# Prologue reordered around an early fourth x block, query-rank transposes moved partly to the tensor engine, and the output layernorm tail pipelined and split

A Trainium2 kernel in raw Bass for eight cores, reviewed for correctness before it was run.

## The reference

~~~python
import numpy as np
import jax
import jax.numpy as jnp
def _softmax(x, axis=-1):
    return jax.nn.softmax(x, axis=axis)
def _gelu(x):
    return jax.nn.gelu(x, approximate=True)
def _silu(x):
    return jax.nn.silu(x)
def _sigmoid(x):
    return jax.nn.sigmoid(x)
def _layernorm(x, axis=-1, eps=1e-5):
    m = jnp.mean(x, axis=axis, keepdims=True)
    v = jnp.var(x, axis=axis, keepdims=True)
    return (x - m) / jnp.sqrt(v + eps)
def _scatter_add(tgt, idx, src, axis=0):
    return tgt.at[idx].add(src)
def _segment_sum(src, seg, n):
    return jax.ops.segment_sum(src, seg, n)
kernel_name = 'mk_seq_postln_d1_jaxref_2048_d8f579'
def setup_inputs(seed: int = 0):
    np.random.seed(seed)
    _w = jnp.asarray
    def _L0_attn_setup():
        import jax, jax.numpy as jnp
        import numpy as np
        import math
        DIM = 2048
        NH = 16
        Q_RANK = 1536
        KV_RANK = 512
        D_NOPE = 128
        D_ROPE = 64
        D_V = 128
        EPS = 1e-06
        B, S = (2, 2048)
        THETA = 10000.0
        def _rms_norm(x, w):
            return x * jax.lax.rsqrt(jnp.mean(x * x, axis=-1, keepdims=True) + EPS) * w
        def _rope_cos_sin(seq_len, d):
            inv_freq = 1.0 / THETA ** (jnp.arange(0, d, 2, dtype=jnp.float32) / d)
            t = jnp.arange(seq_len, dtype=jnp.float32)
            freqs = jnp.outer(t, inv_freq)
            return (jnp.cos(freqs), jnp.sin(freqs))
        def _apply_rope(x, cos, sin):
            x1 = x[..., 0::2]
            x2 = x[..., 1::2]
            c = cos[None, :, None, :]
            s = sin[None, :, None, :]
            o1 = x1 * c - x2 * s
            o2 = x1 * s + x2 * c
            return jnp.stack([o1, o2], axis=-1).reshape(x.shape)
        if __name__ == '__main__':
            inp = setup_inputs()
            y = jax.jit(reference)(**inp)
            print(y.shape, y.dtype)
        key = jax.random.key(seed)
        ks = jax.random.split(key, 10)
        sd = 0.02
        return {'x': jax.random.normal(ks[0], (B, S, DIM), dtype=jnp.float32), 'wq_down': jax.random.normal(ks[1], (Q_RANK, DIM), dtype=jnp.float32) * sd, 'wq_up': jax.random.normal(ks[2], (NH * D_NOPE, Q_RANK), dtype=jnp.float32) * sd, 'wq_rope': jax.random.normal(ks[3], (NH * D_ROPE, Q_RANK), dtype=jnp.float32) * sd, 'q_norm_w': jnp.ones((Q_RANK,), dtype=jnp.float32), 'wkv_down': jax.random.normal(ks[4], (KV_RANK, DIM), dtype=jnp.float32) * sd, 'kv_norm_w': jnp.ones((KV_RANK,), dtype=jnp.float32), 'wkv_up': jax.random.normal(ks[5], (NH * (D_NOPE + D_V), KV_RANK), dtype=jnp.float32) * sd, 'wk_rope': jax.random.normal(ks[6], (D_ROPE, DIM), dtype=jnp.float32) * sd, 'wo': jax.random.normal(ks[7], (DIM, NH * D_V), dtype=jnp.float32) * sd}
    _L0_attn_in = _L0_attn_setup()
    def _L0_ffn_setup():
        import jax, jax.numpy as jnp
        import numpy as np
        HIDDEN = 2048
        INTER = 8192
        MOE_INTER = 1024
        N_ROUTED = 8
        NUM_LOCAL = 8
        TOP_K = 2
        B, S = (4, 2048)
        def _mlp(x, gw, uw, dw):
            g = x @ gw.T
            u = x @ uw.T
            return g * jax.nn.sigmoid(g) * u @ dw.T
        key = jax.random.key(seed)
        ks = jax.random.split(key, 8)
        std = 0.02
        return {'hidden_states': jax.random.normal(ks[0], (B, S, HIDDEN), jnp.float32), 'router_weight': jax.random.normal(ks[1], (N_ROUTED, HIDDEN), jnp.float32) * std, 'sh_gate': jax.random.normal(ks[2], (INTER, HIDDEN), jnp.float32) * std, 'sh_up': jax.random.normal(ks[3], (INTER, HIDDEN), jnp.float32) * std, 'sh_down': jax.random.normal(ks[4], (HIDDEN, INTER), jnp.float32) * std, 'r_gate': jax.random.normal(ks[5], (MOE_INTER, HIDDEN), jnp.float32) * std, 'r_up': jax.random.normal(ks[6], (MOE_INTER, HIDDEN), jnp.float32) * std, 'r_down': jax.random.normal(ks[7], (HIDDEN, MOE_INTER), jnp.float32) * std}
    _L0_ffn_in = _L0_ffn_setup()
    _d = {
        "L0_attn_x": _L0_attn_in["x"],
        "L0_attn_wq_down": _L0_attn_in["wq_down"],
        "L0_attn_wq_up": _L0_attn_in["wq_up"],
        "L0_attn_wq_rope": _L0_attn_in["wq_rope"],
        "L0_attn_q_norm_w": _L0_attn_in["q_norm_w"],
        "L0_attn_wkv_down": _L0_attn_in["wkv_down"],
        "L0_attn_kv_norm_w": _L0_attn_in["kv_norm_w"],
        "L0_attn_wkv_up": _L0_attn_in["wkv_up"],
        "L0_attn_wk_rope": _L0_attn_in["wk_rope"],
        "L0_attn_wo": _L0_attn_in["wo"],
        "L0_ffn_router_weight": _L0_ffn_in["router_weight"],
        "L0_ffn_sh_gate": _L0_ffn_in["sh_gate"],
        "L0_ffn_sh_up": _L0_ffn_in["sh_up"],
        "L0_ffn_sh_down": _L0_ffn_in["sh_down"],
        "L0_ffn_r_gate": _L0_ffn_in["r_gate"],
        "L0_ffn_r_up": _L0_ffn_in["r_up"],
        "L0_ffn_r_down": _L0_ffn_in["r_down"],
    }
    _x0 = _d["L0_attn_x"]
    _d["L0_attn_x"] = jax.random.normal(jax.random.fold_in(jax.random.key(seed), 1), (2, 4096, 2048), dtype=_x0.dtype)
    del _x0
    return _d
def reference(L0_attn_x, L0_attn_wq_down, L0_attn_wq_up, L0_attn_wq_rope, L0_attn_q_norm_w, L0_attn_wkv_down, L0_attn_kv_norm_w, L0_attn_wkv_up, L0_attn_wk_rope, L0_attn_wo, L0_ffn_router_weight, L0_ffn_sh_gate, L0_ffn_sh_up, L0_ffn_sh_down, L0_ffn_r_gate, L0_ffn_r_up, L0_ffn_r_down):
    def _L0_attn_ref(x, wq_down, wq_up, wq_rope, q_norm_w, wkv_down, kv_norm_w, wkv_up, wk_rope, wo):
        import jax, jax.numpy as jnp
        import numpy as np
        import math
        DIM = 2048
        NH = 16
        Q_RANK = 1536
        KV_RANK = 512
        D_NOPE = 128
        D_ROPE = 64
        D_V = 128
        EPS = 1e-06
        B, S = (2, 2048)
        THETA = 10000.0
        def _rms_norm(x, w):
            return x * jax.lax.rsqrt(jnp.mean(x * x, axis=-1, keepdims=True) + EPS) * w
        def _rope_cos_sin(seq_len, d):
            inv_freq = 1.0 / THETA ** (jnp.arange(0, d, 2, dtype=jnp.float32) / d)
            t = jnp.arange(seq_len, dtype=jnp.float32)
            freqs = jnp.outer(t, inv_freq)
            return (jnp.cos(freqs), jnp.sin(freqs))
        def _apply_rope(x, cos, sin):
            x1 = x[..., 0::2]
            x2 = x[..., 1::2]
            c = cos[None, :, None, :]
            s = sin[None, :, None, :]
            o1 = x1 * c - x2 * s
            o2 = x1 * s + x2 * c
            return jnp.stack([o1, o2], axis=-1).reshape(x.shape)
        if __name__ == '__main__':
            inp = setup_inputs()
            y = jax.jit(reference)(**inp)
            print(y.shape, y.dtype)
        bs, seq_len, _ = x.shape
        q_c = _rms_norm(x @ wq_down.T, q_norm_w)
        q_nope = (q_c @ wq_up.T).reshape(bs, seq_len, NH, D_NOPE)
        q_pe = (q_c @ wq_rope.T).reshape(bs, seq_len, NH, D_ROPE)
        kv_c = _rms_norm(x @ wkv_down.T, kv_norm_w)
        kv_up = (kv_c @ wkv_up.T).reshape(bs, seq_len, NH, D_NOPE + D_V)
        k_nope = kv_up[..., :D_NOPE]
        v = kv_up[..., D_NOPE:]
        k_rope_shared = (x @ wk_rope.T).reshape(bs, seq_len, 1, D_ROPE)
        cos, sin = _rope_cos_sin(seq_len, D_ROPE)
        q_pe = _apply_rope(q_pe, cos, sin)
        k_rope_shared = _apply_rope(k_rope_shared, cos, sin)
        k_rope = jnp.broadcast_to(k_rope_shared, (bs, seq_len, NH, D_ROPE))
        q = jnp.concatenate([q_nope, q_pe], axis=-1)
        k = jnp.concatenate([k_nope, k_rope], axis=-1)
        scale = 1.0 / math.sqrt(D_NOPE + D_ROPE)
        scores = jnp.einsum('bqhd,bkhd->bhqk', q, k) * scale
        causal = jnp.tril(jnp.ones((seq_len, seq_len), dtype=bool))
        scores = jnp.where(causal[None, None], scores, -jnp.inf)
        probs = jax.nn.softmax(scores.astype(jnp.float32), axis=-1).astype(q.dtype)
        out = jnp.einsum('bhqk,bkhd->bqhd', probs, v)
        out = out.reshape(bs, seq_len, NH * D_V)
        return out @ wo.T
    def _L0_ffn_ref(hidden_states, router_weight, sh_gate, sh_up, sh_down, r_gate, r_up, r_down):
        import jax, jax.numpy as jnp
        import numpy as np
        HIDDEN = 2048
        INTER = 8192
        MOE_INTER = 1024
        N_ROUTED = 8
        NUM_LOCAL = 8
        TOP_K = 2
        B, S = (4, 2048)
        def _mlp(x, gw, uw, dw):
            g = x @ gw.T
            u = x @ uw.T
            return g * jax.nn.sigmoid(g) * u @ dw.T
        Bsz, Seq, H = hidden_states.shape
        x = hidden_states.reshape(-1, H)
        logits = x.astype(jnp.float32) @ router_weight.astype(jnp.float32).T
        topk_vals, topk_idx = jax.lax.top_k(logits, TOP_K)
        topk_w = jax.nn.softmax(topk_vals, axis=-1)
        slot_mask = (topk_idx < NUM_LOCAL).astype(topk_w.dtype)
        comb_w = jnp.sum(topk_w * slot_mask, axis=-1).astype(x.dtype)
        shared = _mlp(x, sh_gate, sh_up, sh_down)
        routed = _mlp(x, r_gate, r_up, r_down) * comb_w[:, None]
        return (shared + routed).reshape(Bsz, Seq, H)
    x = L0_attn_x
    x = _layernorm(x + _L0_attn_ref(x, L0_attn_wq_down, L0_attn_wq_up, L0_attn_wq_rope, L0_attn_q_norm_w, L0_attn_wkv_down, L0_attn_kv_norm_w, L0_attn_wkv_up, L0_attn_wk_rope, L0_attn_wo), axis=-1)
    x = _layernorm(x + _L0_ffn_ref(x, L0_ffn_router_weight, L0_ffn_sh_gate, L0_ffn_sh_up, L0_ffn_sh_down, L0_ffn_r_gate, L0_ffn_r_up, L0_ffn_r_down), axis=-1)
    return x
~~~

## The kernel before

This version passed the check below.

Parts that the change does not touch are left out, as marked.

~~~python
import numpy as np
import ml_dtypes
from contextlib import ExitStack
import concourse.bass as bass
import concourse.mybir as mybir
from concourse.bass_utils import run_bass_kernel_spmd
F32 = mybir.dt.float32
BF16 = mybir.dt.bfloat16
AX = mybir.AxisListType.X
AF = mybir.ActivationFunctionType
ALU = mybir.AluOpType
NH, DN, DR, DV = 16, 128, 64, 128
QR, KVR, D = 1536, 512, 2048
S = 4096
TOK = 1024
EPS_RMS, EPS_LN = 1e-6, 1e-5
SCALE = float(1.0 / np.sqrt(DN + DR))
PI = float(np.pi)
LN1E4 = float(np.log(10000.0))
NDC = D // 128
NRC = QR // 128
NKC = KVR // 128
NGI = 72
NGR = NGI // 8
class Sem:
    __slots__ = ("h", "n")
    def __init__(self, nc, st, name):
        self.h = st.enter_context(nc.semaphore(name))
# ... lines 29 to 35 left out
class Tokens:
    def __init__(self, nc, st):
        self.nc, self.st = nc, st
        self.held = {}
    def counter(self, name):
        return Sem(self.nc, self.st, name)
    def done(self, sem_, inst, k=1):
        sem_.inc(inst, k)
        return (sem_, sem_.n)
    def need(self, eng, *tokens):
        for tok in tokens:
            if tok is None:
                continue
            key = (id(eng), id(tok[0]))
            if self.held.get(key, 0) < tok[1]:
                self.held[key] = tok[1]
                eng.wait_ge(tok[0].h, tok[1])
def emit_pro(nc, tk, at, PS, kvc, kr, xb, wkd, wqd, wqu, wqr, knw, qnw, pos, cmk,
# ... lines 54 to 56 left out
    NB, NT = S // 512, S // 128
    X = [at(f"X{i}", [128, NDC * 512], BF16, 40 + 16 * i) for i in range(3)]
    WKD = at("WKD", [128, NDC * 576], BF16, 88)
    WQD = at("WQD", [128, 3 * NDC * 512], BF16, 106)
    qcT = at("qcT", [128, NRC * TOK], BF16, 154)
    wbk = at("wbk", [128, KVR], F32, 178)
    wbq = at("wbq", [128, QR], F32, 180)
    cst = [at(f"cst{i}", [128, KVR], BF16, o) for i, o in
           enumerate((186, 187, 203, 204, 205))]
    kt1 = at("kt1", [128, 256], F32, 188)
    kt2 = at("kt2", [128, 256], F32, 189)
    kst = [at(f"kst{i}", [128, 512], BF16, 190 + i) for i in range(2)]
    CT = at("CT", [128, NT * 32], F32, 192)
    ST = at("ST", [128, NT * 32], F32, 196)
    qsts = {0: at("qst", [128, QR], BF16, 200),
            1: kvc[:, 2048:2048 + QR], 2: kvc[:, S + 2048:S + 2048 + QR]}
    smalls = at("smalls", [128, 224], F32, 206)
    kpos, fi, ifa, ifb, ssk, rk = (smalls[:, 32 * k:32 * k + 32]
                                   for k in range(6))
    ssq, rq = smalls[:, 192:200], smalls[:, 200:208]
    cm = smalls[:, 208:211]
    pidi = at("pidi", [128, 128], F32, 207)
    pidb = at("pidb", [128, 128], BF16, 207.5)
    ang, tbo, tbf = (at(f"tb{i}", [128, 1024], F32, 154 + 4 * i)
                     for i in range(3))
    tbk = at("tbk", [128, 1024], mybir.dt.int32, 166)
    c_pe, c_act, c_dve, c_pool = (tk.counter(f"p_{e}")
                                  for e in ("pe", "act", "dve", "pool"))
    d_in = [tk.counter(f"d_in{i}") for i in range(3)]
    d_wk = [tk.counter(f"d_wkd{i}") for i in range(4)]
    d_x0 = [tk.counter(f"d_x0{i}") for i in range(4)]
    d_x = [tk.counter(f"d_x{i}") for i in range(3)]
    d_wq = [tk.counter(f"d_wq{i}") for i in range(3)]
    d_ct = [tk.counter(f"d_ct{i}") for i in range(len(cst))]
    d_kt = [tk.counter(f"d_kt{i}") for i in range(2)]
    d_qt = tk.counter("d_qt")
    d_wr = [tk.counter(f"d_wr{i}") for i in range(2)]
    d_wu = [tk.counter(f"d_wu{i}") for i in range(4)]
    d_rt = [tk.counter(f"d_rt{i}") for i in range(8)]
    d_rs = tk.counter("d_rs")
    d_qs = [tk.counter(f"d_qs{i}") for i in range(4)]
    def pe(inst):
        return done(c_pe, inst)
    def act(inst):
        return done(c_act, inst)
    def dve(inst):
        return done(c_dve, inst)
    def pool(inst):
        return done(c_pool, inst)
    def bank(b, a=0, w=512):
        return PS[:, b * 512 + a:b * 512 + a + w]
    done(d_in[0], syn.dma_start(cm, cmk), 16)
    pos_in = done(d_in[0], syn.dma_start(kpos, pos), 16)
    wk_in, x0_in, x_in, wq_in = [], [], {}, []
    def load_x(kb, *after):
        need(gps, *after)
        x_in[kb] = done(d_x[kb % 3], gps.dma_start(
            X[kb % 3][:].rearrange("p (c t) -> p c t", c=NDC),
            xb[kb].rearrange("c p t -> p c t")), 16)
    def load_wq(s, *after):
        need(gps, *after)
        wq_in.append(done(d_wq[s], gps.dma_start(
            WQD[:, s * 8192:(s + 1) * 8192].rearrange("p (c r) -> p c r",
                                                      c=NDC),
            wqd[s].rearrange("c p r -> p c r")), 16))
    t = pool(gps.iota(fi, [[1, 32]], channel_multiplier=0,
                      allow_small_or_imprecise_dtypes=True))
    need(gps, t)
    id_in = pool(gps.iota(pidi[:], [[1, 128]], channel_multiplier=-1,
                          allow_small_or_imprecise_dtypes=True))
    for i in range(2):
        zero_in = pool(gps.memset(kst[i][:], 0.0))
    for c in range(4):
        if c > 1:
            need(gps, x0_in[c - 2])
        wk_in.append(done(d_wk[c], gps.dma_start(
            WKD[:, c * 2304:(c + 1) * 2304].rearrange("p (c r) -> p c r", c=4),
            wkd[4 * c:4 * c + 4].rearrange("c p r -> p c r")), 16))
        x0_in.append(done(d_x0[c], gps.dma_start(
            X[0][:, c * 2048:(c + 1) * 2048].rearrange("p (c t) -> p c t",
                                                       c=4),
            xb[0, 4 * c:4 * c + 4].rearrange("c p t -> p c t")), 16))
    need(syn, x0_in[0])
    wbk_in = done(d_in[1], syn.dma_start(
        wbk[:], knw.partition_broadcast(128)), 16)
    load_x(1, x0_in[2])
    load_x(2, x0_in[3])
    load_wq(0, x_in[1])
    load_wq(1, x_in[2])
    load_wq(2, wq_in[0])
    need(syn, x_in[1])
    wbq_in = done(d_in[2], syn.dma_start(
        wbq[:], qnw.partition_broadcast(128)), 16)
    need(vec, id_in)
    id_in = dve(vec.tensor_scalar(pidb[:], pidi[:], 0.0, 1.0, ALU.is_equal,
                                  ALU.mult))
    c_hi = float(np.float32(LN1E4 / 32.0))
    c_lo = LN1E4 / 32.0 - c_hi
    need(vec, t)
    dve(vec.tensor_scalar(ifa, fi, -c_hi, 0.0, ALU.mult, ALU.add))
    t = dve(vec.tensor_scalar(ifb, fi, -c_lo, 0.0, ALU.mult, ALU.add))
    need(vec, t)
    t = dve(vec.tensor_tensor(ifa, ifa, ifb, ALU.add))
    need(sca, t)
    t = act(sca.activation(ifb, ifa, AF.Exp))
    need(vec, t, pos_in)
    t = dve(vec.tensor_tensor(
        ang[:].rearrange("p (t f) -> p t f", f=32),
        ifb.unsqueeze(1).to_broadcast([128, NT, 32]),
        kpos.unsqueeze(2).to_broadcast([128, NT, 32]), ALU.mult))
    tab_in = []
    for dst, off in ((ST, 0.0), (CT, PI / 2)):
        need(vec, t)
        t = dve(vec.tensor_scalar(tbo[:], ang[:], off, 0.0, ALU.add, ALU.add))
        need(vec, t)
        t = dve(vec.tensor_scalar(tbf[:], tbo[:], PI, 1.0 / (2 * PI), ALU.add,
                                  ALU.mult))
        need(vec, t)
        t = dve(vec.tensor_copy(tbk[:], tbf[:]))
        need(vec, t)
        t = dve(vec.tensor_copy(tbf[:], tbk[:]))
        need(vec, t)
        t = dve(vec.tensor_scalar(tbf[:], tbf[:], 2 * PI, 0.0, ALU.mult,
                                  ALU.add))
        need(vec, t)
        t = dve(vec.tensor_tensor(dst[:], tbo[:], tbf[:], ALU.subtract))
        need(vec, t)
        t = dve(vec.tensor_scalar(tbf[:], dst[:], PI, 2 * PI, ALU.is_gt,
                                  ALU.mult))
        need(vec, t)
        t = dve(vec.tensor_tensor(dst[:], dst[:], tbf[:], ALU.subtract))
        need(vec, t)
        t = dve(vec.tensor_scalar(tbf[:], dst[:], -PI, 2 * PI, ALU.is_lt,
                                  ALU.mult))
        need(vec, t)
        t = dve(vec.tensor_tensor(dst[:], dst[:], tbf[:], ALU.add))
        need(sca, t)
        tab_in.append(act(sca.activation(dst[:], dst[:], AF.Sin)))
    free = {}
    x_used = {}
    rotated = [None]
    ct_done, kt_done, qt_done = [None] * len(cst), [None] * 2, None
    def kv_mm(kb, i, dc, b, kb_, ko):
        xs = X[kb % 3][:, dc * 512 + i * 128:dc * 512 + i * 128 + 128]
        ten.matmul(bank(b), xs, WKD[:, dc * 576:dc * 576 + 512],
                   start=(dc == 0), stop=(dc == NDC - 1))
        return ten.matmul(bank(kb_, ko, 64), xs,
                          WKD[:, dc * 576 + 512:dc * 576 + 576],
                          start=(dc == 0), stop=(dc == NDC - 1))
    def scale_of(r, ss, n, after):
        need(vec, after)
        t = dve(vec.tensor_scalar(r, ss, 1.0 / n, EPS_RMS, ALU.mult, ALU.add))
        need(sca, t)
        t = act(sca.activation(r, r, AF.Sqrt))
        need(vec, t)
        return dve(vec.reciprocal(r, r))
    to_turn, turned = [], [None]
    def turn_kv():
        n, t = to_turn.pop(0)
        s = n % len(cst)
        need(ten, id_in, t, free.get(7))
        for c in range(NKC):
            mm = ten.matmul(bank(7, c * 128, 128),
                            cst[s][:, c * 128:c * 128 + 128], pidb[:],
                            start=True, stop=True)
        ct_done[s] = pe(mm)
        need(sca, ct_done[s])
        free[7] = turned[0] = act(sca.activation(
            kvc[:].rearrange("p (c t) -> p c t", c=NKC)
            [:, :, n * 128:(n + 1) * 128],
            bank(7).rearrange("p (c t) -> p c t", t=128), AF.Copy))
    def kv_norm(n, b, t):
        s = n % len(cst)
        need(sca, t, ct_done[s])
        t = act(sca.activation(cst[s][:], bank(b), AF.Square,
                               accum_out=ssk[:, n:n + 1]))
        t = scale_of(rk[:, n:n + 1], ssk[:, n:n + 1], KVR, t)
        need(vec, t, wbk_in)
        free[b] = dve(vec.scalar_tensor_tensor(
            cst[s][:], bank(b), rk[:, n:n + 1], wbk[:], ALU.mult, ALU.mult))
        if n < 12:
            to_turn.append((n, free[b]))
            return
        need(syn, free[b])
        ct_done[s] = done(d_ct[s], syn.dma_start(
            kvc[:].rearrange("p (c t) -> p c t", c=NKC)
            [:, :, n * 128:(n + 1) * 128], cst[s][:], transpose=True), 16)
    def rotate(src, n, cs, sn, t1, t2, dst, after):
        s4 = src.rearrange("p n (h f) -> p n h f", h=2)
        need(vec, after, rotated[0], *tab_in)
        dve(vec.tensor_tensor(
            t1.rearrange("p (n h f) -> p n h f", h=2, f=32), s4, cs, ALU.mult))
        u = t2.rearrange("p (n h f) -> p n h f", h=2, f=32)
        dve(vec.tensor_tensor(u[:, :, 0, :], s4[:, :, 1, :], sn, ALU.mult))
        t = dve(vec.tensor_tensor(u[:, :, 1, :], s4[:, :, 0, :], sn,
                                  ALU.mult))
        v = t1.rearrange("p (n h f) -> p n h f", h=2, f=32)
        need(vec, t)
        dve(vec.tensor_tensor(dst[:, :, 0:32], v[:, :, 0, :], u[:, :, 0, :],
                              ALU.subtract))
        rotated[0] = dve(vec.tensor_tensor(
            dst[:, :, 32:64], v[:, :, 1, :], u[:, :, 1, :], ALU.add))
        return t, rotated[0]
    def k_rope(kb, src, after, banks):
        s = kb % 2
        need(vec, kt_done[s], zero_in)
        pad = kst[s][:].rearrange("p (n f) -> p n f", f=128)[:, 1:4, 64:72]
        if kb > 1:
            dve(vec.tensor_scalar(pad[:, :, kb - 2:kb - 1], cm.unsqueeze(2),
                                  0.0, 0.0, ALU.mult, ALU.mult))
        dve(vec.tensor_copy(pad[:, :, kb:kb + 1], cm.unsqueeze(2)))
        c4 = CT[:, kb * 128:kb * 128 + 128].rearrange("p (n f) -> p n f", f=32)
        s4 = ST[:, kb * 128:kb * 128 + 128].rearrange("p (n f) -> p n f", f=32)
        t, t2 = rotate(
            src, 4, c4.unsqueeze(2).to_broadcast([128, 4, 2, 32]), s4,
            kt1[:], kt2[:],
            kst[s][:].rearrange("p (n f) -> p n f", f=128), after)
        for b in banks:
            free[b] = t
        need(syn, t2)
        kt_done[s] = done(d_kt[s], syn.dma_start(
            kr[:, kb * 512:kb * 512 + 512].rearrange("k (b q) -> k b q", b=4),
            kst[s][:].rearrange("q (b k) -> q b k", b=4), transpose=True), 16)
    def q_slab(kb, s, b):
        need(ten, wq_in[s], free.get(b))
        for dc in range(NDC):
            mm = ten.matmul(
                bank(b), X[kb % 3][:, dc * 512:dc * 512 + 128],
                WQD[:, s * 8192 + dc * 512:s * 8192 + dc * 512 + 512],
                start=(dc == 0), stop=(dc == NDC - 1))
        x_used[kb] = pe(mm)
    def q_norm(kb, b):
        nonlocal qt_done
        src = bank(b, 0, QR)
        qst = qsts.get(kb, qsts[0])
        need(sca, x_used[kb], qt_done if kb > 2 else None)
        t = act(sca.activation(qst[:], src, AF.Square,
                               accum_out=ssq[:, kb:kb + 1]))
        t = scale_of(rq[:, kb:kb + 1], ssq[:, kb:kb + 1], QR, t)
        need(vec, t, wbq_in)
        t = dve(vec.scalar_tensor_tensor(
            qst[:], src, rq[:, kb:kb + 1], wbq[:], ALU.mult, ALU.mult))
        free[b] = free[b + 1] = free[b + 2] = t
        need(syn, t)
        qt_done = done(d_qt, syn.dma_start(
            qcT[:].rearrange("p (c t) -> p c t", c=NRC)
            [:, :, kb * 128:(kb + 1) * 128], qst[:], transpose=True), 16)
    def q_down(kb):
        for s in range(3):
            q_slab(kb, s, s)
        q_norm(kb, 0)
    for c in range(4):
        need(ten, wk_in[c], x0_in[c])
        for i in range(4):
            for dc in range(4 * c, 4 * c + 4):
                mm = kv_mm(0, i, dc, i, 4 + i, 0)
            if c == 3:
                kv_norm(i, i, pe(mm))
    t = (c_pe, c_pe.n)
    k_rope(0, PS[:, 2048:4096].rearrange("p (n f) -> p n f", f=512)
           [:, :, 0:64], t, (4, 5, 6, 7))
    def kv_tile(kb, i):
        n = kb * 4 + i
        b, kb_ = 3 + n % 2, 5 + kb % 2
        need(ten, x_in[kb], free.get(b), free.get(kb_) if i == 0 else None)
        for dc in range(NDC):
            mm = kv_mm(kb, i, dc, b, kb_, i * 64)
        t = x_used[kb] = pe(mm)
        kv_norm(n, b, t)
        if i == 3:
            k_rope(kb, bank(kb_, 0, 256).rearrange("p (n f) -> p n f", f=64),
                   t, (kb_,))
    for kb in range(1, 3):
        for i in range(4):
            kv_tile(kb, i)
            turn_kv()
    for s in range(3):
        q_slab(0, s, s)
        if to_turn:
            turn_kv()
        q_slab(1, s, 3 + s)
        if to_turn:
            turn_kv()
    load_x(3, x_used[0])
    load_x(4, x_used[1], x_in[3])
    q_norm(0, 0)
    q_norm(1, 3)
    q_down(2)
    load_x(5, x_used[2], x_in[4])
    for kb in range(3, NB):
        kv_tile(kb, 0)
        q_down(kb)
        for i in range(1, 4):
            kv_tile(kb, i)
        if kb + 3 < NB:
            load_x(kb + 3, x_used[kb])
    kv_in = [*ct_done, *kt_done, turned[0]]
    WR = [at(f"WR{i}", [128, NRC * 512], BF16, o) for i, o in
          enumerate((72, 40))]
    WU = [at(f"WU{i}", [128, NRC * 512], BF16, o) for i, o in
          enumerate((56, 88, 124, 136))]
    qt1 = at("qt1", [128, 1024], F32, 148)
    qt2 = at("qt2", [128, 1024], F32, 52)
    rst = [at(f"rst{i}", [128, 1024], BF16, 100 + 2 * i) for i in range(8)]
    rT = [at(f"rT{i}", [128, 1024], BF16, o) for i, o in
          enumerate((*range(178, 192, 2), 84))]
    qns = [at(f"qns{i}", [128, 512], BF16, 68 + i) for i in range(4)]
    wr_in, wu_in = [], []
    for i in range(2):
        need(gps, x_used[NB - 3 + i])
        wr_in.append(done(d_wr[i], gps.dma_start(
            WR[i][:].rearrange("p (c r) -> p c r", c=NRC),
            wqr[i].rearrange("c p r -> p c r")), 16))
    for g in range(4):
        need(gps, x_used[NB - 1])
        wu_in.append(done(d_wu[g], gps.dma_start(
            WU[g][:].rearrange("p (c r) -> p c r", c=NRC),
            wqu[g].rearrange("c p r -> p c r")), 16))
    rt_done, qs_done = [], [None] * 4
    need(syn, *kv_in)
    for i in range(8):
        b = i % 2 * 2
        need(ten, free.get(b), free.get(b + 1), qt_done, *wr_in)
        for s in range(2):
            for rc in range(NRC):
                mm = ten.matmul(
                    bank(b + s), qcT[:, rc * TOK + i * 128:
                                     rc * TOK + i * 128 + 128],
                    WR[s][:, rc * 512:rc * 512 + 512],
                    start=(rc == 0), stop=(rc == NRC - 1))
        t = pe(mm)
        c1 = CT[:, i * 128:i * 128 + 32].unsqueeze(1)
        s1 = ST[:, i * 128:i * 128 + 32].unsqueeze(1)
        t, t2 = rotate(
            bank(b, 0, 1024).rearrange("p (n f) -> p n f", f=64), 16,
            c1.unsqueeze(2).to_broadcast([128, 16, 2, 32]),
            s1.to_broadcast([128, 16, 32]), qt1[:], qt2[:],
            rst[i][:].rearrange("p (n f) -> p n f", f=64), t)
        free[b] = free[b + 1] = t
        need(syn, t2)
        rt_done.append(done(d_rt[i], syn.dma_start(
            rT[i][:].rearrange("k (b q) -> k b q", b=8),
            rst[i][:].rearrange("q (b k) -> q b k", b=8), transpose=True), 16))
    rope_done = t2
    n = 0
    for h in range(NH):
        for tt in range(2):
            b, u = 4 + n % 4, n % 4
            n += 1
            need(ten, wu_in[h // 4], free.get(b))
            for rc in range(NRC):
                mm = ten.matmul(
                    bank(b), WU[h // 4][:, rc * 512 + h % 4 * 128:
                                        rc * 512 + h % 4 * 128 + 128],
                    qcT[:, rc * TOK + tt * 512:rc * TOK + tt * 512 + 512],
                    start=(rc == 0), stop=(rc == NRC - 1))
            need(sca, pe(mm), qs_done[u])
            free[b] = act(sca.activation(qns[u][:], bank(b), AF.Copy))
            need(syn, free[b])
            qs_done[u] = done(d_qs[u], syn.dma_start(
                qspn[h, :, tt * 512:tt * 512 + 512], qns[u][:]), 16)
            if 4 <= n < 12:
                i = n - 4
                need(syn, rt_done[i])
                rs_done = done(d_rs, syn.dma_start(
                    qspp[:, :, i * 128:(i + 1) * 128].rearrange(
                        "b p q -> p b q"),
                    rT[i][:].rearrange("p (b q) -> p b q", b=8)), 16)
    return {"kv": kv_in, "q": [*qs_done, rs_done, rope_done], "bank": free,
            "x": x_used[NB - 1], "qt": qt_done, "rope": rope_done, "rt": rt_done}
def emit_attn(nc, tk, at, PS, kvc, kr, qspn, qspp, wku, msk, qpad, OH,
              rdy):
    ten, vec, sca, gps, syn = nc.tensor, nc.vector, nc.scalar, nc.gpsimd, nc.sync
    need, done = tk.need, tk.done
    VH = [at(f"VH{i}", [128, S], BF16, 72 + 8 * i) for i in range(3)]
    NKB = 12
    KB = at("KB", [128, NKB * 512], BF16, 104)
    wkg = [at(f"wkgC{i}", [128, NKC * 512], BF16, 116 + 4 * i)
           for i in range(2)]
    PtB = at("PtB", [128, 32 * 512], BF16, 124)
    PtA = at("PtA", [128, 16 * 512], BF16, 156)
    P = [at(f"P{i}", [128, 1024], BF16, o) for i, o in
         enumerate((*range(96, 104, 2), *range(172, 192, 2)))]
    NP = len(P)
    qn = [at(f"qnC{i}", [128, TOK], BF16, 192 + 2 * i) for i in range(2)]
# ... lines 442 to 457 left out
    d_tp = [tk.counter(f"d_tp{t}") for t in range(9)]
    def pe(inst):
        return done(c_pe, inst)
    def act(inst):
        return done(c_act, inst)
    def dve(inst):
# ... lines 464 to 470 left out
    NB = len(blocks)
# ... lines 472 to 504 left out
    def kslot(h, blk):
        n = (h * 8 + 7 - blk) % NKB
        return KB[:, n * 512:(n + 1) * 512]
    def evict(on_act, dst, src, tok):
        if on_act:
            need(sca, tok)
            return act(sca.activation(dst, src, AF.Copy))
        need(vec, tok)
        return dve(vec.tensor_copy(dst, src))
    def k_job(h, j, on_act=True):
        f = fill_bank()
        g, hh, blk = h // 2, h % 2, 7 - j
# ... lines 517 to 526 left out
    def vslot(g, kc):
        return VH[(2 * g + kc // 16) % 3][:, kc % 16 * 256:kc % 16 * 256 + 256]
    def v_job(g, i, on_act=True):
        f = fill_bank()
        need(ten, f_free[f], wk_in[g])
# ... lines 532 to 568 left out
    def s_block(h, b):
# ... lines 570 to 574 left out
        B = PS[:, w3 * 1024:w3 * 1024 + w]
# ... lines 576 to 666 left out
    def turn_pe(n):
        for _ in range(min(n, len(by_pe))):
# ... lines 669 to 675 left out
            B = PS[:, t_bank[k] * 512:t_bank[k] * 512 + 512]
# ... lines 677 to 710 left out
    for h in range(NH):
# ... lines 712 to 732 left out
        for b in range(NB):
# ... lines 734 to 742 left out
            for _, fn, a in now:
                fn(*a)
            held.append(s_block(h, b))
            t, off, w = blocks[b]
            unit += w // 512
            if late and late[0][0] <= h * NB + b:
                finish(*late.pop(0)[1:])
            turn_blocks()
            if b == cols_of[t][-1]:
                late.append((h * NB + b + 2, h, t))
            if b == 3 and h >= 1 and h + 1 < NH:
                load_q(h + 1)
            if last and b in (5, 8, 11, 14):
                yield {"kv_used": wk_used[NH // 2 - 1], "s14": s_end[h - 1],
                       "pt14": pt_in[(h - 1, 1)]}
            if b == 8 and h % 2 == 1 and h // 2 + 2 < NH // 2:
                load_wk(h // 2 + 2)
        for _, fn, a in jobs:
            fn(*a)
        if last:
            exp_block(*held.pop())
            for _, *a in late:
                finish(*a)
# ... lines 766 to 770 left out
    for c in range(8):
        pv_chunk(NH - 1, 5, c)
        turn_pe(2 if c in (2, 4) else 1)
    res["pvb"] = {c: pv_used[(NH - 1, 5, c)] for c in range(8)}
    res["ob"] = o_in[(NH - 1, 5)]
# ... lines 776 to 781 left out
def emit_tail(nc, tk, at, PS, xr, wo_, rw, wgu, wdn, out_, OH, attn):
    ten, vec, sca, gps, syn = nc.tensor, nc.vector, nc.scalar, nc.gpsimd, nc.sync
    need, done = tk.need, tk.done
    NT = TOK // 128
    xs = [at(f"xs{i}", [128, D], F32, o) for i, o in
          enumerate((136, 144, 152, 160, 112, 104, 120, 128))]
    x1T = at("x1T", [128, NDC * TOK], BF16, 168)
    W0 = at("W0", [128, 16384], BF16, 0)
# ... lines 790 to 793 left out
    small = at("small", [128, 448], F32, 202.75)
    names = (("stats", 24), ("mv", 2), ("sdv", 1), ("rst", 1), ("nmr", 1),
             ("lg", 8), ("lgh", 8), ("tmk", 8), ("m1", 1), ("m2", 1),
             ("cmb", 1))
    part, o = {}, 0
    for name, k in names:
        part[name] = small[:, o:o + k * NT]
        o += k * NT
    stats, mv, sdv, rst, nmr, lg, lgh, tmk, m1, m2, cmb = (
        part[name] for name, _ in names)
    pg = [PS[:, 2048 + k * 512:2560 + k * 512] for k in range(2)]
    pu = [PS[:, 3072 + k * 512:3584 + k * 512] for k in range(2)]
    pd = [PS[:, k * 512:(k + 1) * 512] for k in range(4)]
    c_pe, c_act, c_dve = (tk.counter(f"c_{e}") for e in ("pe", "act", "dve"))
    d_xs = [tk.counter(f"d_xs{i}") for i in range(2 * NT)]
    d_wo = [tk.counter(f"d_wo{i}") for i in range(5)]
    d_tr = [tk.counter(f"d_tr{i}") for i in range(2)]
    d_gu = [tk.counter(f"d_gu{i}") for i in range(4)]
    d_wd = [tk.counter(f"d_wd{i}") for i in range(4)]
    d_rw = [tk.counter(f"d_rw{i}") for i in range(2)]
    d_out = tk.counter("d_out")
    def pe(inst):
        return done(c_pe, inst)
    def act(inst):
        return done(c_act, inst)
    def dve(inst):
        return done(c_dve, inst)
    def xtile(i, a=0, b=D):
        return xs[i][:, a:b]
    pd_free = [None] * 4
    n_pd = [0]
    def next_pd():
        k = n_pd[0] % 4
        n_pd[0] += 1
        need(ten, pd_free[k])
        return k
    def row_stats(i, db, after):
        need(vec, after)
        return dve(vec.bn_stats(
            stats[:, i * 24 + db * 6:i * 24 + db * 6 + 6],
            xtile(i, db * 512, db * 512 + 512)))
    def row_norm(i, after):
        need(vec, after)
        t = dve(vec.bn_aggr(mv[:, 2 * i:2 * i + 2],
                            stats[:, i * 24:i * 24 + 24]))
        need(vec, t)
        t = dve(vec.tensor_scalar(sdv[:, i:i + 1], mv[:, 2 * i + 1:2 * i + 2],
                                  1.0, EPS_LN, ALU.mult, ALU.add))
        need(sca, t)
        t = act(sca.activation(sdv[:, i:i + 1], sdv[:, i:i + 1], AF.Sqrt))
        need(vec, t)
        t = dve(vec.reciprocal(rst[:, i:i + 1], sdv[:, i:i + 1]))
        need(vec, t)
        return dve(vec.tensor_scalar(nmr[:, i:i + 1], mv[:, 2 * i:2 * i + 1],
                                     rst[:, i:i + 1], -1.0, ALU.mult, ALU.mult))
    wo_used = [None] * 4
    tr_done = [None] * 2
    x1T_in = [None] * NT
    x1_in = [None] * NT
    x1T3 = x1T[:].rearrange("p (c t) -> p c t", c=NDC)
    def x1_tile(i, after):
        t = row_norm(i, after)
        s = i % 2
        need(vec, tr_done[s])
        t2 = dve(vec.tensor_scalar(stg[s][:], xtile(i), mv[:, 2 * i:2 * i + 1],
                                   rst[:, i:i + 1], ALU.subtract, ALU.mult))
        need(syn, t2)
        tr_done[s] = done(d_tr[s], syn.dma_start(
            x1T3[:, :, i * 128:(i + 1) * 128], stg[s][:], transpose=True), 16)
        x1T_in[i] = tr_done[s]
        need(sca, t, t2)
        x1_in[i] = act(sca.activation(xtile(i), xtile(i), AF.Identity,
                                      bias=nmr[:, i:i + 1],
                                      scale=rst[:, i:i + 1]))
    def wo_slab(db):
        return (W0 if db < 2 else W1)[:, db % 2 * 8192:db % 2 * 8192 + 8192]
    wo_in, xs_in = {}, {}
    def load_wo(db, *after, h0=0, h1=NH, sem_=None):
        need(gps, *after)
        wo_in[db] = done(sem_ or d_wo[db], gps.dma_start(
            wo_slab(db)[:, h0 * 512:h1 * 512].rearrange(
                "p (h c) -> p h c", c=512),
            wo_[db, h0:h1].rearrange("h p c -> p h c")), 16)
    def load_x(eng, half, i, *after):
        need(eng, *after)
        a, b = half * 1024, half * 1024 + 1024
        xs_in[(i, half)] = done(d_xs[2 * i + half], eng.dma_start(
            xtile(i, a, b), xr[i * 128:(i + 1) * 128, a:b]), 16)
    def project_heads(i, db, k, heads):
        for h in heads:
# ... lines 884 to 888 left out
    def add_rows(i, db, k, mm):
        wo_used[db] = t = pe(mm)
        need(vec, t, xs_in[(i, db // 2)])
        xd = xtile(i, db * 512, db * 512 + 512)
        pd_free[k] = dve(vec.tensor_tensor(xd, xd, pd[k], ALU.add))
        t = row_stats(i, db, pd_free[k])
        if db == 3:
# ... lines 896 to 904 left out
    load_wo(0, h0=8, sem_=d_wo[4])
    load_x(sca, 0, 4, a["s15"])
    load_x(sca, 0, 5)
    pd_free[0] = pd_free[1] = a["s_free"][0]
    pd_free[2] = pd_free[3] = a["s_free"][1]
    need(ten, a["o14"], half_in)
    first = [(i, next_pd()) for i in (4, 5, 6, 7)]
    for i, k in first:
        project_heads(i, 0, k, range(8))
        a["turn"](2 if i == 4 else 1)
    a = next(attn)
    load_x(sca, 0, 6, a["pvb"][0])
    load_x(sca, 0, 7, a["pvb"][2])
    load_x(sca, 0, 0, a["pvb"][4])
    load_x(sca, 0, 1, a["pvb"][6])
    load_wo(1)
    need(ten, a["ob"], wo_in[0])
# ... lines 922 to 1021 left out
    N_LG = 128
# ... lines 1023 to 1030 left out
    def logits_part(n):
# ... lines 1032 to 1034 left out
        need(vec, rw_in[half], x1_in[i])
        dst = (lgh if half == 0 else lg)[:, q:q + 1]
        jk = PS[:, (n % 2) * 1024:(n % 2) * 1024 + 1024]
        need(vec, pd_free[2 * (n % 2)], pd_free[2 * (n % 2) + 1])
        t = dve(vec.scalar_tensor_tensor(
            jk, xtile(i, half * 1024, half * 1024 + 1024), 1.0, rwt[half],
            ALU.mult, ALU.mult, accum_out=dst))
        pd_free[2 * (n % 2)] = pd_free[2 * (n % 2) + 1] = t
        rw_used[half] = t
        if i == 7:
            load_rw(r + 2)
    def comb():
        l3 = lg.rearrange("p (i e) -> p i e", e=8)
        t3 = tmk.rearrange("p (i e) -> p i e", e=8)
        need(vec, *rw_used)
        t = dve(vec.tensor_tensor(lg, lg, lgh, ALU.add))
        need(vec, t)
        t = dve(vec.reduce_max(m1, l3, axis=AX))
        need(vec, t)
        t = dve(vec.tensor_tensor(t3, l3, m1.unsqueeze(2).to_broadcast(
            [128, NT, 8]), ALU.subtract))
        need(vec, t)
        t = dve(vec.tensor_scalar(lgh, tmk, 0.0, -1e30, ALU.is_ge,
                                  ALU.mult))
        need(vec, t)
        t = dve(vec.tensor_tensor(tmk, tmk, lgh, ALU.add))
        need(vec, t)
        t = dve(vec.reduce_max(m2, t3, axis=AX))
        need(sca, t)
        t = act(sca.activation(m2, m2, AF.Exp))
        need(vec, t)
        t = dve(vec.tensor_scalar(m1, m2, 1.0, 0.0, ALU.add, ALU.add))
        need(vec, t)
        t = dve(vec.reciprocal(m1, m1))
        need(vec, t)
        t = dve(vec.tensor_tensor(m2, m2, m1, ALU.mult))
        need(vec, t)
        cmb_in = dve(vec.tensor_tensor(cmb, m1, m2, ALU.add))
        need(vec, cmb_in)
    steps = [(gi, tt) for tt in (1, 0) for gi in range(4)]
    steps += [(gi, tt) for gi in range(4, NGI) for tt in (1, 0)]
    n_lg = 0
    for gi, tt in steps:
        gate_up(gi, tt)
        if tt == 0 and gi + 4 < NGI:
            load_gu(gi + 4)
        if tt == 0 and gi < 4:
            load_wd(gi)
        if (gi, tt) == (0, 0):
            load_rw(0)
            load_rw(1)
        for _ in range(5 if tt == 0 and gi > 0 or gi >= 4 else 0):
            if n_lg < N_LG:
                logits_part(n_lg)
                n_lg += 1
        if (gi, tt) == (15, 0):
            while n_lg < N_LG:
                logits_part(n_lg)
                n_lg += 1
            comb()
            down(0)
        if tt == 1 and gi >= 16 and gi % 8 == 0:
            down(gi // 8 - 1)
    g = NGR - 1
    for i in range(NT):
        for db in range(4):
            t = row_stats(i, db, down_block(g, i, db))
        t = row_norm(i, t)
        need(sca, t)
        t = act(sca.activation(xtile(i), xtile(i), AF.Identity,
                               bias=nmr[:, i:i + 1], scale=rst[:, i:i + 1]))
        need(syn, t)
        out_in = done(d_out, syn.dma_start(out_[i * 128:(i + 1) * 128, :],
                                           xtile(i)), 16)
    need(syn, out_in)
def build_nc():
    nc = bass.Bass("TRN2", target_bir_lowering=False)
    def din(name, shape):
        return nc.dram_tensor(name, shape, F32, kind="ExternalInput").ap()
    xb = din("xb", [S // 512, NDC, 128, 512])
    wqd = din("wqd", [3, NDC, 128, 512])
    wqu = din("wqu", [4, NRC, 128, 512])
    wqr = din("wqr", [2, NRC, 128, 512])
    qnw = din("qnw", [1, QR])
    wkd = din("wkd", [NDC, 128, KVR + DR])
    knw = din("knw", [1, KVR])
    wku = din("wku", [KVR, NH * 256])
# ... lines 1122 to 1130 left out
    out_ = nc.dram_tensor("out", [TOK, D], F32, kind="ExternalOutput").ap()
    qspn = nc.dram_tensor("qspn", [NH, 128, TOK], BF16, kind="Internal").ap()
    qspp = nc.dram_tensor("qspp", [NH // 2, 128, TOK], BF16,
                          kind="Internal").ap()
    st = ExitStack()
    with st:
        base0 = -(-nc.sbuf_base // 32) * 32
        def at(name, shape, dt, kb):
            return nc.alloc_sbuf_tensor_at(name, shape, dt,
                                           offset=base0 + int(kb * 1024))
        PS = st.enter_context(nc.psum_tensor("PS", [128, 4096], F32))
        kvc = at("kvc", [128, NKC * S], BF16, 0)
        kr = at("kr", [128, S], BF16, 32)
        OH = at("OH", [128, NH * TOK], BF16, 40)
        tk = Tokens(nc, st)
        rdy = emit_pro(nc, tk, at, PS, kvc, kr, xb, wkd, wqd, wqu, wqr, knw,
                       qnw, pos, cmk, qspn, qspp)
        attn = emit_attn(nc, tk, at, PS, kvc, kr, qspn, qspp, wku, msk, qpad,
                         OH, rdy)
        emit_tail(nc, tk, at, PS, xr, wo_, rw, wgu, wdn, out_, OH, attn)
    return nc
def _halves(n):
# ... lines 1153 to 1172 left out
def kernel(**inp):
# ... lines 1174 to 1204 left out
    for core in range(8):
# ... lines 1206 to 1216 left out
        m["cmk"] = np.tile(np.where(np.array(order[1:]) < j, 0, -1e15).astype(
# ... lines 1218 to 1229 left out
~~~

## The change

The fourth token block is loaded early into the upper half of each `kvc` chunk, so the key/value projection of four blocks runs without waiting for an X slot. The compressed queries of blocks 0 to 3 are transposed on TensorE against the identity `pidb` and copied by ScalarE into `qcT`, while later blocks keep the DMA transpose. In the tail, each row's final normalisation is delayed behind the next row's first down block. The last row is split between ScalarE and VectorE, and its two halves are stored from two queues.

~~~diff
--- before.py
+++ after.py
@@ -67,14 +67,13 @@
     kt2 = at("kt2", [128, 256], F32, 189)
     kst = [at(f"kst{i}", [128, 512], BF16, 190 + i) for i in range(2)]
     CT = at("CT", [128, NT * 32], F32, 192)
     ST = at("ST", [128, NT * 32], F32, 196)
-    qsts = {0: at("qst", [128, QR], BF16, 200),
-            1: kvc[:, 2048:2048 + QR], 2: kvc[:, S + 2048:S + 2048 + QR]}
+    qst, qst2 = (at(f"qst{o}", [128, QR], BF16, o) for o in (200, 36))
     smalls = at("smalls", [128, 224], F32, 206)
     kpos, fi, ifa, ifb, ssk, rk = (smalls[:, 32 * k:32 * k + 32]
                                    for k in range(6))
-    ssq, rq = smalls[:, 192:200], smalls[:, 200:208]
+    ssq, rq = smalls[:, 192:208], smalls[:, 212:220]
     cm = smalls[:, 208:211]
     pidi = at("pidi", [128, 128], F32, 207)
     pidb = at("pidb", [128, 128], BF16, 207.5)
     ang, tbo, tbf = (at(f"tb{i}", [128, 1024], F32, 154 + 4 * i)
@@ -84,9 +83,9 @@
                                   for e in ("pe", "act", "dve", "pool"))
     d_in = [tk.counter(f"d_in{i}") for i in range(3)]
     d_wk = [tk.counter(f"d_wkd{i}") for i in range(4)]
     d_x0 = [tk.counter(f"d_x0{i}") for i in range(4)]
-    d_x = [tk.counter(f"d_x{i}") for i in range(3)]
+    d_x = [tk.counter(f"d_x{i}") for i in range(4)]
     d_wq = [tk.counter(f"d_wq{i}") for i in range(3)]
     d_ct = [tk.counter(f"d_ct{i}") for i in range(len(cst))]
     d_kt = [tk.counter(f"d_kt{i}") for i in range(2)]
     d_qt = tk.counter("d_qt")
@@ -107,13 +106,27 @@
         return PS[:, b * 512 + a:b * 512 + a + w]
     done(d_in[0], syn.dma_start(cm, cmk), 16)
     pos_in = done(d_in[0], syn.dma_start(kpos, pos), 16)
     wk_in, x0_in, x_in, wq_in = [], [], {}, []
+    x3v = kvc[:].rearrange("p (a t) -> p a t", a=NKC)[:, :, S // 2:]
+    qcT3 = qcT[:].rearrange("p (c t) -> p c t", c=NRC)
     def load_x(kb, *after):
         need(gps, *after)
+        if kb == 3:
+            for a in range(NKC):
+                x_in[kb] = done(d_x[3], gps.dma_start(
+                    x3v[:, a, :].rearrange("p (c t) -> p c t", c=4),
+                    xb[kb, 4 * a:4 * a + 4].rearrange("c p t -> p c t")), 16)
+            return
         x_in[kb] = done(d_x[kb % 3], gps.dma_start(
             X[kb % 3][:].rearrange("p (c t) -> p c t", c=NDC),
             xb[kb].rearrange("c p t -> p c t")), 16)
+    def x_of(kb, dc, i):
+        if kb == 3:
+            o = dc % 4 * 512 + i * 128
+            return x3v[:, dc // 4, o:o + 128]
+        o = dc * 512 + i * 128
+        return X[kb % 3][:, o:o + 128]
     def load_wq(s, *after):
         need(gps, *after)
         wq_in.append(done(d_wq[s], gps.dma_start(
             WQD[:, s * 8192:(s + 1) * 8192].rearrange("p (c r) -> p c r",
@@ -140,12 +153,13 @@
     wbk_in = done(d_in[1], syn.dma_start(
         wbk[:], knw.partition_broadcast(128)), 16)
     load_x(1, x0_in[2])
     load_x(2, x0_in[3])
-    load_wq(0, x_in[1])
-    load_wq(1, x_in[2])
+    load_x(3, x_in[1])
+    load_wq(0, x_in[2])
+    load_wq(1, x_in[3])
     load_wq(2, wq_in[0])
-    need(syn, x_in[1])
+    need(syn, x_in[2])
     wbq_in = done(d_in[2], syn.dma_start(
         wbq[:], qnw.partition_broadcast(128)), 16)
     need(vec, id_in)
     id_in = dve(vec.tensor_scalar(pidb[:], pidi[:], 0.0, 1.0, ALU.is_equal,
@@ -196,9 +210,9 @@
     x_used = {}
     rotated = [None]
     ct_done, kt_done, qt_done = [None] * len(cst), [None] * 2, None
     def kv_mm(kb, i, dc, b, kb_, ko):
-        xs = X[kb % 3][:, dc * 512 + i * 128:dc * 512 + i * 128 + 128]
+        xs = x_of(kb, dc, i)
         ten.matmul(bank(b), xs, WKD[:, dc * 576:dc * 576 + 512],
                    start=(dc == 0), stop=(dc == NDC - 1))
         return ten.matmul(bank(kb_, ko, 64), xs,
                           WKD[:, dc * 576 + 512:dc * 576 + 576],
@@ -233,9 +247,9 @@
         t = scale_of(rk[:, n:n + 1], ssk[:, n:n + 1], KVR, t)
         need(vec, t, wbk_in)
         free[b] = dve(vec.scalar_tensor_tensor(
             cst[s][:], bank(b), rk[:, n:n + 1], wbk[:], ALU.mult, ALU.mult))
-        if n < 12:
+        if n < 16:
             to_turn.append((n, free[b]))
             return
         need(syn, free[b])
         ct_done[s] = done(d_ct[s], syn.dma_start(
@@ -280,32 +294,62 @@
     def q_slab(kb, s, b):
         need(ten, wq_in[s], free.get(b))
         for dc in range(NDC):
             mm = ten.matmul(
-                bank(b), X[kb % 3][:, dc * 512:dc * 512 + 128],
+                bank(b), x_of(kb, dc, 0),
                 WQD[:, s * 8192 + dc * 512:s * 8192 + dc * 512 + 512],
                 start=(dc == 0), stop=(dc == NDC - 1))
         x_used[kb] = pe(mm)
-    def q_norm(kb, b):
+    st_free = [None] * 2
+    def turn_q(kb, *banks):
+        u = int(kb in (2, 3))
+        t = st_free[u]
+        for g in range(3):
+            b = banks[g % 2]
+            need(ten, t, free.get(b))
+            for c in range(4):
+                o = g * 512 + c * 128
+                mm = ten.matmul(bank(b, c * 128, 128),
+                                (qst, qst2)[u][:, o:o + 128], pidb[:],
+                                start=True, stop=True)
+            st_free[u] = pe(mm)
+            need(sca, st_free[u])
+            free[b] = turned[0] = act(sca.activation(
+                qcT3[:, 4 * g:4 * g + 4, kb * 128:(kb + 1) * 128],
+                bank(b).rearrange("p (c t) -> p c t", t=128), AF.Copy))
+    def q_norm(kb, *parts):
         nonlocal qt_done
-        src = bank(b, 0, QR)
-        qst = qsts.get(kb, qsts[0])
-        need(sca, x_used[kb], qt_done if kb > 2 else None)
-        t = act(sca.activation(qst[:], src, AF.Square,
-                               accum_out=ssq[:, kb:kb + 1]))
+        u = int(kb in (2, 3))
+        st = (qst, qst2)[u]
+        need(sca, x_used[kb], st_free[u])
+        for k, (b, s, w) in enumerate(parts):
+            c = kb + 8 * k
+            t = act(sca.activation(
+                st[:, 512 * s:512 * s + 512 * w], bank(b, 0, w * 512),
+                AF.Square, accum_out=ssq[:, c:c + 1]))
+        if len(parts) > 1:
+            need(vec, t)
+            t = dve(vec.tensor_tensor(ssq[:, kb:kb + 1], ssq[:, kb:kb + 1],
+                                      ssq[:, c:c + 1], ALU.add))
         t = scale_of(rq[:, kb:kb + 1], ssq[:, kb:kb + 1], QR, t)
         need(vec, t, wbq_in)
-        t = dve(vec.scalar_tensor_tensor(
-            qst[:], src, rq[:, kb:kb + 1], wbq[:], ALU.mult, ALU.mult))
-        free[b] = free[b + 1] = free[b + 2] = t
+        for b, s, w in parts:
+            t = dve(vec.scalar_tensor_tensor(
+                st[:, 512 * s:512 * s + 512 * w], bank(b, 0, w * 512),
+                rq[:, kb:kb + 1], wbq[:, s * 512:(s + w) * 512],
+                ALU.mult, ALU.mult))
+            for x in range(w):
+                free[b + x] = t
+        st_free[u] = t
+        if kb < 4:
+            return
         need(syn, t)
-        qt_done = done(d_qt, syn.dma_start(
-            qcT[:].rearrange("p (c t) -> p c t", c=NRC)
-            [:, :, kb * 128:(kb + 1) * 128], qst[:], transpose=True), 16)
+        qt_done = st_free[u] = done(d_qt, syn.dma_start(
+            qcT3[:, :, kb * 128:(kb + 1) * 128], st[:], transpose=True), 16)
     def q_down(kb):
         for s in range(3):
             q_slab(kb, s, s)
-        q_norm(kb, 0)
+        q_norm(kb, (0, 0, 3))
     for c in range(4):
         need(ten, wk_in[c], x0_in[c])
         for i in range(4):
             for dc in range(4 * c, 4 * c + 4):
@@ -325,32 +369,41 @@
         kv_norm(n, b, t)
         if i == 3:
             k_rope(kb, bank(kb_, 0, 256).rearrange("p (n f) -> p n f", f=64),
                    t, (kb_,))
-    for kb in range(1, 3):
+    for kb in range(1, 4):
         for i in range(4):
             kv_tile(kb, i)
             turn_kv()
+    for s in range(2):
+        for kb, b in ((1, 0), (2, 3), (0, 6)):
+            q_slab(kb, s, b + s)
+            if to_turn:
+                turn_kv()
+    q_slab(1, 2, 2)
+    load_x(4, x_used[1])
+    q_norm(1, (0, 0, 3))
+    q_slab(2, 2, 5)
+    load_x(5, x_used[2], x_in[4])
+    q_norm(2, (3, 0, 3))
+    q_slab(0, 2, 2)
+    load_x(6, x_used[0], x_in[5])
+    turn_q(1, 0, 1)
+    q_norm(0, (6, 0, 2), (2, 2, 1))
     for s in range(3):
-        q_slab(0, s, s)
-        if to_turn:
-            turn_kv()
-        q_slab(1, s, 3 + s)
-        if to_turn:
-            turn_kv()
-    load_x(3, x_used[0])
-    load_x(4, x_used[1], x_in[3])
-    q_norm(0, 0)
-    q_norm(1, 3)
-    q_down(2)
-    load_x(5, x_used[2], x_in[4])
-    for kb in range(3, NB):
+        q_slab(3, s, 3 + s)
+    turn_q(2, 0, 1)
+    q_norm(3, (3, 0, 3))
+    turn_q(0, 0, 1)
+    for kb in range(4, NB):
         kv_tile(kb, 0)
+        if kb == 4:
+            turn_q(3, 6, 7)
         q_down(kb)
         for i in range(1, 4):
             kv_tile(kb, i)
-        if kb + 3 < NB:
-            load_x(kb + 3, x_used[kb])
+        if kb == 4:
+            load_x(7, x_used[4])
     kv_in = [*ct_done, *kt_done, turned[0]]
     WR = [at(f"WR{i}", [128, NRC * 512], BF16, o) for i, o in
           enumerate((72, 40))]
     WU = [at(f"WU{i}", [128, NRC * 512], BF16, o) for i, o in
@@ -375,9 +428,9 @@
     rt_done, qs_done = [], [None] * 4
     need(syn, *kv_in)
     for i in range(8):
         b = i % 2 * 2
-        need(ten, free.get(b), free.get(b + 1), qt_done, *wr_in)
+        need(ten, free.get(b), free.get(b + 1), qt_done, turned[0], *wr_in)
         for s in range(2):
             for rc in range(NRC):
                 mm = ten.matmul(
                     bank(b + s), qcT[:, rc * TOK + i * 128:
@@ -810,9 +863,9 @@
     d_tr = [tk.counter(f"d_tr{i}") for i in range(2)]
     d_gu = [tk.counter(f"d_gu{i}") for i in range(4)]
     d_wd = [tk.counter(f"d_wd{i}") for i in range(4)]
     d_rw = [tk.counter(f"d_rw{i}") for i in range(2)]
-    d_out = tk.counter("d_out")
+    d_out, d_out2 = tk.counter("d_out"), tk.counter("d_out2")
     def pe(inst):
         return done(c_pe, inst)
     def act(inst):
         return done(c_act, inst)
@@ -831,17 +884,18 @@
         need(vec, after)
         return dve(vec.bn_stats(
             stats[:, i * 24 + db * 6:i * 24 + db * 6 + 6],
             xtile(i, db * 512, db * 512 + 512)))
-    def row_norm(i, after):
+    def row_var(i, after):
         need(vec, after)
         t = dve(vec.bn_aggr(mv[:, 2 * i:2 * i + 2],
                             stats[:, i * 24:i * 24 + 24]))
         need(vec, t)
         t = dve(vec.tensor_scalar(sdv[:, i:i + 1], mv[:, 2 * i + 1:2 * i + 2],
                                   1.0, EPS_LN, ALU.mult, ALU.add))
         need(sca, t)
-        t = act(sca.activation(sdv[:, i:i + 1], sdv[:, i:i + 1], AF.Sqrt))
+        return act(sca.activation(sdv[:, i:i + 1], sdv[:, i:i + 1], AF.Sqrt))
+    def row_scale(i, t):
         need(vec, t)
         t = dve(vec.reciprocal(rst[:, i:i + 1], sdv[:, i:i + 1]))
         need(vec, t)
         return dve(vec.tensor_scalar(nmr[:, i:i + 1], mv[:, 2 * i:2 * i + 1],
@@ -851,9 +905,9 @@
     x1T_in = [None] * NT
     x1_in = [None] * NT
     x1T3 = x1T[:].rearrange("p (c t) -> p c t", c=NDC)
     def x1_tile(i, after):
-        t = row_norm(i, after)
+        t = row_scale(i, row_var(i, after))
         s = i % 2
         need(vec, tr_done[s])
         t2 = dve(vec.tensor_scalar(stg[s][:], xtile(i), mv[:, 2 * i:2 * i + 1],
                                    rst[:, i:i + 1], ALU.subtract, ALU.mult))
@@ -1095,19 +1149,35 @@
             down(0)
         if tt == 1 and gi >= 16 and gi % 8 == 0:
             down(gi // 8 - 1)
     g = NGR - 1
+    out_in = []
+    def finish_row(i, t):
+        t = row_scale(i, t)
+        w = D // 2 if i == NT - 1 else D
+        need(sca, t)
+        t2 = act(sca.activation(xtile(i, 0, w), xtile(i, 0, w), AF.Identity,
+                                bias=nmr[:, i:i + 1], scale=rst[:, i:i + 1]))
+        need(syn, t2)
+        out_in.append(done(d_out, syn.dma_start(
+            out_[i * 128:(i + 1) * 128, 0:w], xtile(i, 0, w)), 16))
+        if w < D:
+            need(vec, t)
+            t = dve(vec.tensor_scalar(
+                xtile(i, w, D), xtile(i, w, D), mv[:, 2 * i:2 * i + 1],
+                rst[:, i:i + 1], ALU.subtract, ALU.mult))
+            need(sca, t)
+            out_in.append(done(d_out2, sca.dma_start(
+                out_[i * 128:(i + 1) * 128, w:D], xtile(i, w, D)), 16))
+    held = None
     for i in range(NT):
         for db in range(4):
             t = row_stats(i, db, down_block(g, i, db))
-        t = row_norm(i, t)
-        need(sca, t)
-        t = act(sca.activation(xtile(i), xtile(i), AF.Identity,
-                               bias=nmr[:, i:i + 1], scale=rst[:, i:i + 1]))
-        need(syn, t)
-        out_in = done(d_out, syn.dma_start(out_[i * 128:(i + 1) * 128, :],
-                                           xtile(i)), 16)
-    need(syn, out_in)
+            if db == 0 and held:
+                finish_row(*held)
+        held = i, row_var(i, t)
+    finish_row(*held)
+    need(syn, *out_in)
 def build_nc():
     nc = bass.Bass("TRN2", target_bir_lowering=False)
     def din(name, shape):
         return nc.dram_tensor(name, shape, F32, kind="ExternalInput").ap()
~~~

## The check

The check is the build for the chip, then a run in the instruction-level simulator with its race detector on. The run must end, and the outputs must be finite and agree with the reference within bounds. The ways it can end:

A. it passes
B. a data race: two accesses to the same memory (SBUF, PSUM or DRAM) that nothing orders, a PSUM bank conflict among them
C. a semaphore race: a wait that different increments can meet, or an increment or clear that is not ordered with a wait and can change what the wait sees
D. deadlock or hang: instructions wait on each other for ever, whether the build finds the cycle, the simulator stops, or the run times out
E. NaN or inf turns up in an output or on the way
F. wrong values: finite, but they differ from the reference by more than the check allows
G. a read of memory that was never written or still holds another tile's data, or an access out of bounds
H. the build refuses the kernel: no space, an operand or instruction that the hardware rules do not allow, or a check of the builder such as low-precision accumulation
I. the chip stops the program with an error

## The review, before the run

**Block 3 inside `kvc`.** `x3v` covers columns 2048 to 4095 of each of four chunks, and 4 × 2048 = 16 × 512 elements. `x_of` uses chunk `dc // 4` and offset `dc % 4 * 512`, which matches `load_x`. `turn_kv` now covers n < 16, columns 0 to 2047, so it is disjoint. The first write above 2048 is the DMA of n = 16. It follows `free[b]`, hence the PE token of `kv_tile(4, 0)`, which comes after every `q_slab(3, ...)`. The four loads put 64 on `d_x[3]` and only 64 is waited on, so that is safe.

**`qst2` inside `kr`.** 36 to 39 KB is `kr` columns 2048 to 3583, which are blocks 4 to 6. Its last reader is `turn_q(3, 6, 7)`. `k_rope(4)` waits for the later PE token of `kv_tile(4, 3)` before its DMA is issued. Blocks 0 to 3 end exactly at 36 KB. Safe.

**X slots.** Blocks 4, 5, 6 and 7 go to X[1], X[2], X[0] and X[1], each after the `x_used` of the previous tenant. The WR loads still wait for blocks 5 and 6, the last tenants of X[2] and X[0].

**`cst` and `to_turn`.** Four tiles are pending after block 3 and there are six chances to turn them. Tile n takes slot n % 5 after n-5 was turned. Safe.

**PSUM banks.**
- Query block 1 uses banks 0 to 2, block 2 uses 3 to 5, and block 0 uses 6, 7 and then 2.
- `q_slab(0, 2, 2)` waits on `free[2]` from `q_norm(1)`, and bank 7 waits on the last `turn_kv` copy.
- `turn_q` waits on `free.get(b)` for every group; banks 6 and 7 are free when block 3 is turned.
- Every transpose matmul is start and stop, so nothing accumulates across groups.

**`qst`, `qcT` and numerics.**
- `st_free` passes between the DVE write, the PE read and, from block 4, the DMA read.
- The old tables under `qcT` are finished before the last Sin activation, which precedes the copies on ScalarE.
- Readers wait on `qt_done` (64 after four DMAs) and `turned[0]`.
- The two-part sum uses `ssq` columns 0 and 8. `ssq` 192:208, `cm` 208:211 and `rq` 212:220 do not overlap.
- The transpose orientation is right, and bf16 through the identity is exact.

**Progress.** The PE, ACT and DVE orders through `q_norm` and `turn_q` have no cycle. The syn queue waits only on work already issued.

**Tail arithmetic.** `row_var` and `row_scale` are the old chain split in two. The last row's halves are disjoint, and its DVE form equals the one in `x1_tile`. Both stores follow their writers.

**Tail semaphore: the place that deserves least trust.** All eight syn stores increment one counter, `done(d_out, syn.dma_start(...))`, and nothing between them waits on it. The old code kept only the last token, so its single wait was for 128, the full total.

`out_in` is now a list and the kernel ends with `need(syn, *out_in)`. `need` skips a wait only if a value at least as high is already held. The tokens ascend as 16, 32, 48, ..., 128, so eight waits on `d_out` are emitted, then 16 on `d_out2`.

By the wait for 16, eight stores of 16 each have been issued with no order among their completions. Any store, or parts of several, can satisfy it, and the same holds up to 112. The Trainium skill, "DMA: Bandwidth & Descriptors", says DMA completion is not FIFO per issuing engine and warns against partial-count waits on a semaphore shared by DMAs in flight.

The final wait for 128 still protects the data, so values would be right. A detector that checks which increments can meet a wait has reason to object. Elsewhere the shown code gives concurrent transfers their own counters (`d_rt`, `d_xs`, `d_x0`) or waits only for the total (`d_rs`, `d_in[0]`). The remaining doubt is whether the detector treats stores from one queue as ordered.

Chances: A 34%, B 6%, C 47%, D 3%, E 1%, F 4%, G 2%, H 2%, I 1%.

Forecast: C.

## The result

The version failed with a semaphore race.

~~~text
SemaphoreRace: SP (I-22846) waits for semaphore $185 d_out >= 16, which can be met by SP (I-22392) (incremented it to 16) and also by SP (I-22841) (incremented it to 128): on hardware the wait may pass after either.
~~~

## The repair

A later version passed the same check. Against the failing version:

~~~diff
--- before.py
+++ after.py
@@ -1170,19 +1170,19 @@
                 out_[i * 128:(i + 1) * 128, w:D], xtile(i, w, D)), 16))
     held = None
     for i in range(NT):
         for db in range(4):
             t = row_stats(i, db, down_block(g, i, db))
             if db == 0 and held:
                 finish_row(*held)
         held = i, row_var(i, t)
     finish_row(*held)
-    need(syn, *out_in)
+    need(syn, *out_in[-2:])
 def build_nc():
     nc = bass.Bass("TRN2", target_bir_lowering=False)
     def din(name, shape):
         return nc.dram_tensor(name, shape, F32, kind="ExternalInput").ap()
     xb = din("xb", [S // 512, NDC, 128, 512])
     wqd = din("wqd", [3, NDC, 128, 512])
     wqu = din("wqu", [4, NRC, 128, 512])
     wqr = din("wqr", [2, NRC, 128, 512])
     qnw = din("qnw", [1, QR])
~~~

## Why

The fault is in the output tail. `out_in` became a list, `out_in.append(done(d_out, syn.dma_start(` adds one token per row, and the kernel ends with `need(syn, *out_in)`.

Count the tokens. `finish_row` runs once for each of the `NT` = 8 rows: rows 0 to 6 inside the loop, row 7 after it. Each call issues one store from `syn` that adds 16 to `d_out`, so the tokens are 16, 32, ..., 128. Row 7 also issues one store from `sca` on `d_out2`, with token 16. The list has nine entries.

`need` emits a wait whenever the value already held is lower than the token. The tokens ascend and nothing had waited on `d_out` before. The last line therefore turns into waits for 16, 32, ..., 128 on `d_out` and one for 16 on `d_out2`.

All eight stores stand earlier in the `syn` queue than the first of these waits. The lines between them, such as `need(syn, t2)`, wait for the computation of the next row and never for the completion of an earlier store. No wait in the code orders the eight completions among themselves.

To the detector a count of 16 can thus come from the first store or from the last, and the message says this. On a chip it can also be made up of parts of several. The wait `d_out >= 16` can be met by I-22392, which took the count to 16, and by I-22841, which took it to 128. By the count above, these are the `d_out` stores of row 0 and row 7.

The version before was safe because `out_in` was overwritten by each row. Its single wait was for 128, which only all eight increments together can reach.

The repair is one line: `need(syn, *out_in[-2:])`. The last two entries are the `d_out` token of row 7, which is 128, and the `d_out2` token, which is 16. The first is the full total and the second has a single increment, so neither wait has a choice of increments. The seven waits for partial counts are gone.

This cures the ambiguity and gives up no protection. The wait for 128 already implied every smaller one, and each row's store reads its own `xtile(i)`, which nothing writes again before the end. The one-line repair passed the same check. The rest of the change therefore needed no repair: the early block 3 in `kvc`, the transposes of `turn_q`, the new `ssq` columns, and the split of `row_var` from `row_scale`.

The message names only the wait for 16. That the waits for 32 to 112 would be reported in the same way follows from the same count, but is not run.

## On a chip

The partial waits give no path to wrong output on a chip. The wait for 16 could pass before row 0 has landed, but the next work on `syn` is only more waits, and the one for 128 still needs all eight stores. The Trainium skill page "DMA: Bandwidth & Descriptors" says that with two DMAs in flight on one semaphore the later one's early increments can fill the count before the earlier one has fully landed, so the early pass is possible and could do harm wherever data were used behind such a partial wait; no chip run is shown.

## The review in hindsight

The review forecast C and named the line, the semaphore and the lowest ambiguous count. The deciding step was to expand `need(syn, *out_in)` into the waits it emits: "The tokens ascend as 16, 32, 48, ..., 128, so eight waits on `d_out` are emitted, then 16 on `d_out2`." It then set those waits against eight stores already issued with no wait on `d_out` between them, and against the old code's single wait for 128.

It left one doubt open, whether the detector treats stores from one queue as ordered. The message answers it, because both increments and the wait belong to SP. The review also said that values would stay right because the last wait is for the total, which agrees with a repair that keeps that wait and the one on `d_out2`. The areas it closed as safe went unchanged into the version that passed.

## What to carry to other kernels

When a single completion token becomes a list of tokens, write out the waits that the list expands to. Several DMAs in flight on one semaphore support only a wait for the full total, even if all of them are issued from one queue. Wait for the full total on each semaphore before anything more is issued on it, or give each transfer its own semaphore if its completion is needed separately. An extra wait for a partial count proves nothing about a particular transfer, and the race detector rejected one here although a later wait made it redundant.
